# A change to a kernel

A Trainium2 kernel in raw Bass for eight cores. Each change is traced through the code before it is run; then its result is given, and at the end why.

## The inputs

From the reference program:

~~~python
kernel_name = 'mk_conv_attn_hybrid_d2_conv_nchw96_83e6d9'
~~~

The reference program's inputs, by name, type and shape, before any split over the cores:

~~~text
x: float32 [8, 96, 56, 56]
L0_conv_w_qkv: float32 [288, 96]
L0_conv_b_qkv: float32 [288]
L0_conv_w_dm: float32 [49, 64, 7, 7]
L0_conv_b_dm: float32 [49]
L0_conv_bias_table: float32 [49, 3]
L0_conv_w_proj: float32 [96, 96]
L0_conv_b_proj: float32 [96]
L1_attn_Wqkv: float32 [96, 288]
L1_attn_bqkv: float32 [288]
L1_attn_Wff: float32 [96, 96]
L1_attn_bff: float32 [96]
L1_ffn_W1: float32 [384, 96]
L1_ffn_b1: float32 [384]
L1_ffn_W2: float32 [96, 384]
L1_ffn_b2: float32 [96]
~~~

## The kernel

This version passes the check below. Parts that the changes do not touch are left out, as marked.

~~~python
import concourse.bass as bass
from concourse import mybir
from contextlib import ExitStack
F32, F32R, BF16 = mybir.dt.float32, mybir.dt.float32r, mybir.dt.bfloat16
F16, F8 = mybir.dt.float16, mybir.dt.float8e5
ALU = mybir.AluOpType
ACT = mybir.ActivationFunctionType
AX = mybir.AxisListType
CORES = 8
C, H, W = 96, 56, 56
N = H * W
NH, HD, WIN = 3, 32, 7
NO = WIN * WIN
PAD = WIN // 2
HP, WP = H + 2 * PAD, W + 2 * PAD
CA = C + 1
ROWS2 = H // 2
ROWP = HP // 2
NP = 7
TILES = 15
PN = ROWP * TILES
XN = HP * TILES
MN = ROWS2 * (W // 4)
YT = 4
ZERO, HALF, TWO, MTWO, ONE, MONE, INF = range(NP)
# ... lines 26 to 34 stand in the diff
KDVE = (MTWO, MONE, INF)
KACT = (ZERO, HALF, TWO, ONE)
LAST_EV = 8
LAST_LG = 3
T = 4
# ... lines 40 to 42 left out
T = 4
QW = T + WIN - 1
NQ = QW * QW
NB1 = W // T
NB = NB1 * NB1
HB = NB // 2
UNITS = NH * 4
SEG, LEAD = 131, 30
NCH = 7
CP = N // NCH
CB = NB // NCH
SR = CP // W + 2 * PAD
VR = 6
QUADS = NB // 4
ZG = 4
ZSUB = [(0, 2), (2, 4), (4, 6), (6, 7)]
STRIPS = 5
PT = CP // 4
# ... lines 61 to 64 left out
AV = (("value_sum", 0, 0), ("windows", 0, 2), ("windows", 0, 3), ("project", 1), ("tok_split", 2),
      ("value_sum", 0, 1), ("tok_n", 2), ("residual", 1), ("windows", -1, 0), ("value_sum", 0, 2), ("tok_t", 1),
      ("value_sum", 0, 3), ("windows", -1, 1), ("gram", 2))
ONCE = {0: [("soft_max", UNITS - 2)], 1: [("soft_exp", UNITS - 2)], 2: [("probs", UNITS - 2)],
        3: [("soft_max", UNITS - 1)], 4: [("soft_exp", UNITS - 1), ("strip", 5)], 6: [("probs", UNITS - 1)],
        8: [("strip", 6)]}
SLOT = (("ln2_n", 1), ("attn", 0), ("hidden", 2, 0), ("ln2", 0), ("q_bf16", 1), ("hidden", 2, 1),
        ("hidden", 2, 2), ("ffn_out", 3), ("xq", 1), ("ffn_bias", 3))
# ... lines 73 to 87 stand in the diff
            out.append(("conv", h, k, 0))
# ... lines 89 to 108 stand in the diff
                out.append(("prep", prep))
                prep += 1
            if h == NH - 1 and k == 6:
                out.append(("windows", 0))
# ... lines 113 to 126 stand in the diff
                    out.append((what, t, *m))
    out.append(("gram_sum",))
    out += [("chain", c) for c in range(CHAIN)]
    for k in range(NCH + 3):
        for what, behind, *m in SLOT:
            if what == "attn":
# ... lines 133 to 137 left out
def build(nc, x_d, w_qkv, b_qkv, w_dm, b_dm, table, w_proj, b_proj, wqkv1, bqkv1, wff, bff,
          w1, b1, w2, b2, out_d):
    ctx = ExitStack()
    with ctx:
        def sb(name, shape, dt=F32):
            return ctx.enter_context(nc.sbuf_tensor(name, shape, dt))
# ... lines 144 to 155 stand in the diff
        hid_ps, y_ps = (PS[5], PS[4], PS[1]), PS[2]
        ident = sb("ident", [128, 128])
        identb = sb("identb", [128, 128], BF16)
        x1 = sb("x1", [C, N])
        xp = sb("xp", [CA, HP * WP])
        ws = sb("ws", [128, 1576])
        lg = sb("lg", [2 * NO, T, MN])
        ev = sb("ev", [2 * NO, 7, MN])
        ex = sb("ex", [HB, 2, 8, NO])
        exw = sb("exw", [HB, 4, T * (SEG + 1)])
        ah = sb("ah", [128, NB, NH * T * T], F16)
# ... lines 167 to 173 stand in the diff
        wpt = sb("wpt", [C, C])
        ph = sb("ph", [CA, NH, C])
        bo = sb("bo", [2 * NO, NH]); bdm = sb("bdm", [2 * NO, 1])
        bp = sb("bp", [C, 1])
        gmat = sb("gmat", [C, C])
# ... lines 179 to 187 left out
        with ExitStack() as conv_ctx:
            dx = conv_ctx.enter_context(nc.sbuf_tensor("dx", [128, 6, PN], F32))
            gx = conv_ctx.enter_context(nc.sbuf_tensor("gx", [128, 4, PN], F32))
            rx = conv_ctx.enter_context(nc.sbuf_tensor("rx", [128, 2, PN], F32))
            pl = conv_ctx.enter_context(nc.sbuf_tensor("pl", [128, NP, PN], F32))
# ... lines 193 to 222 left out
        s_b1q = ws[:, 1232:1233].bitcast(F8)[:, 0:FF]
        s_b2q = ws[0:C, 1233:1234].bitcast(F8)[:, 0:1]
        s_w1b = ws[:, 1240:1384].bitcast(BF16).rearrange("p (m c) -> p m c", m=FF)
        s_w2b = ws[0:C, 1384:1576].bitcast(BF16)
# ... lines 227 to 252 stand in the diff
         attn_mm, t1_ok, t1_t, q8_ok, qb_ok, xq_t, xq_ok,
         hid_mm, h16_ok, h16b_ok, h16c_ok, h8_ok, y_mm, y16_ok, y16b_ok, o_ok, out_ok0, out_ok1) = \
            [S[n] for n in names.split()]
        out_ok, x_in = (out_ok0, out_ok1), (x_in0, x_in1)
        N_CONST_GN, N_CONST_QK, N_CONST, N_WIN, N_ALL = 3, 9, 15, 17, 20
        xp_v = xp[:, :].rearrange("p (r c) -> p r c", c=WP)
        x1_rows = x1[:, :].rearrange("p (r c) -> p r c", c=W)
        XN_ROWS = ((0, 32), (32, H))
# ... lines 261 to 277 stand in the diff
            flat = exw[:, slot * 2 + vy, 0:T * (SEG + 1)]
            return flat.rearrange("p (x s) -> p x s", s=SEG + 1)[:, :, LEAD:LEAD + WIN * QW]\
                .rearrange("p x (i j) -> p x i j", j=QW)[:, :, :, 0:WIN]
        def unit(g):
            return g // 2 % 2, g // 4, g % 2
        def lt_bank(g):
            return PS[6] if g % 2 and g < UNITS - 2 else PS[3]
# ... lines 285 to 287 left out
        def probs_v(t, g, vy):
            half, h, a = unit(g)
            n0 = h * T * T + (2 * a + vy) * T
# ... lines 291 to 299 left out
        def run(stages):
            for what, *a in ORDER:
                if what in stages:
                    stages[what](*a)
        block = ctx.enter_context(nc.Block())
        @block.sync
        def _(e):
# ... lines 307 to 315 left out
            for dst, src in (
# ... lines 317 to 326 left out
                e.dma_start(dst, src, allow_slow_non_contiguous=True).then_inc(w_in, 16)
# ... lines 328 to 334 left out
        def _(e):
            made = [0]
            def const(ins):
                ins.then_inc(const_ok, 1)
                made[0] += 1
                e.wait_ge(const_ok, made[0])
# ... lines 341 to 350 left out
            const(e.affine_select(out=ident[:, :], in_=ident[:, :], compare_op=ALU.not_equal, fill=1.0, base=0,
                                  pattern=[[-1, 128]], channel_multiplier=1))
            const(e.memset(mhalf[:, :], -0.5))
            e.memset(xp[:, 0:PAD * WP + PAD], 0.0)
            e.memset(xp[:, (HP - PAD) * WP - PAD:HP * WP], 0.0)
            const(e.memset(bass.AP(xp, PAD * WP + PAD + W, [[HP * WP, CA], [WP, H - 1], [1, 2 * PAD]]), 0.0))
# ... lines 357 to 372 stand in the diff
                    const(e.memset(vh[:, :, :, CA:128], 0.0))
                    const(e.memset(vl[:, :, :, CA:128], 0.0))
                    assert made[0] == N_WIN
                elif 1 < t < STRIPS:
                    e.wait_ge(conv_ok, NP * NH)
                elif t >= STRIPS:
                    e.wait_ge(win_ok, 7 * (t - STRIPS + 1))
                src = bass.AP(xp, 2 * T * t * WP, [[HP * WP, CA], [T, NB1], [WP, SR], [1, QW]])
                dst = strip_buf[t % STRIPS].rearrange("p (b y x) -> p b y x", y=SR, x=QW)
                e.tensor_copy(dst, src).then_inc(strip_ok, 1)
# ... lines 383 to 387 left out
            def rstd(n):
                e.wait_ge(mv_ok, n + 1)
                e.tensor_scalar(trs[:, n % 2, :], tmv[:, n % 2, :, 1], 1e-5, None, ALU.add).then_inc(eps_ok, 1)
                e.wait_ge(eps_ok, n + 1)
                e.tensor_tensor(trs[:, n % 2, :], trs[:, n % 2, :], mhalf[0:PT, :], ALU.pow).then_inc(trs_ok, 1)
# ... lines 393 to 396 left out
            def ffn_out(t):
# ... lines 398 to 400 left out
                e.tensor_tensor(xo[:, t % 2, :], x1[:, t * CP:(t + 1) * CP], y16, ALU.add).then_inc(o_ok, 1)
            run({"strip": strip_part, "tok_t": rstd, "tok_split": tok_split,
                 "ln2": lambda t: rstd(NCH + t), "ffn_out": ffn_out})
        @block.tensor
# ... lines 405 to 430 stand in the diff
                if h == 0:
# ... lines 432 to 439 stand in the diff
                                    xp_v[:, 2 * r0 + f:2 * r1:2, :], start=True, stop=True)
                last.then_inc(raw_mm, 1)
            def conv(h, k, part):
                gg = product(h, k)
                if part == 0:
# ... lines 445 to 457 stand in the diff
                        last = e.matmul(conv_bank(gg), wt[:, weight(k, part), y * 2 * NO:(y + 1) * 2 * NO], rhs,
                                        start=(part == 0 and y == 0 and term == 0),
                                        stop=(part == GROUPS[k] - 1 and y == YT - 1 and term == 2))
                if part == GROUPS[k] - 1:
                    last.then_inc(conv_ok, 1)
            def prep(n):
                b = prep_ps
                if n == 0:
                    e.wait_ge(w_in, 16 * NW)
                    e.wait_ge(const_ok, N_CONST)
# ... lines 468 to 485 left out
            def soft_max(g):
                e.wait_ge(lg_ok, LAST_LG * (g // 4 + 1))
                e.wait_ge(ev_free, len(KDVE) * (g // 4 + 1))
                if g == UNITS - 1:
                    e.wait_ge(al_ok, 2 * g)
                elif g >= 2:
                    e.wait_ge(al_ok, 2 * g - 2)
                for x in range(T):
                    last = e.transpose(lt_bank(g)[0:HB, x * 2 * NO:(x + 1) * 2 * NO], lg_v(g, x),
                                       ident[0:2 * NO, 0:2 * NO])
# ... lines 496 to 501 stand in the diff
                    o0 = LEAD - QW * (2 * (g % 2) + vy)
                    for px in range(T):
                        o = px * SEG + o0
                        last = e.transpose(probs_bank(g, vy)[0:NQ, px:T * (HB - 1) + px + 1:T],
                                           exw[:, g % 2 * 2 + vy, o:o + NQ], ident[0:HB, 0:HB])
                    last.then_inc(pt_ok, 1)
            def windows(q):
                t = q // 7
                if q % 7 == 0:
                    strip_wait(e, t)
# ... lines 512 to 520 stand in the diff
                    by, bx = (4 * q + b) // NB1 - 2 * t, (4 * q + b) % NB1
                    o = (bx * SR + T * by) * QW
                    last = e.transpose(win_ps[q % 3][0:NQ, b * CA:(b + 1) * CA],
                                       strip_buf[t % STRIPS][:, o:o + NQ], ident[0:CA, 0:CA])
                last.then_inc(win_ok, 1)
            def value_sum(zg):
# ... lines 527 to 529 left out
                e.wait_ge(al_ok, 2 * UNITS if 4 * q1 > HB else 2 * UNITS - 4)
# ... lines 531 to 534 left out
                for q in range(q0, q1):
                    for b in range(4):
                        blk = 4 * q + b
                        o = (blk - 4 * q0) * NH * T * T
                        for n, (a, v) in enumerate(((ah, vh), (al, vh), (ah, vl))):
                            last = e.matmul(z_ps[zg % 2][:, o:o + NH * T * T], v[:, q % VR, b, :],
                                            a[0:NQ, blk, :], start=(n == 0), stop=(n == 2))
# ... lines 542 to 548 stand in the diff
                    last = e.matmul(proj_ps[0:C, 0:CP], ph[:, h, :], zv[:, :, h * T * T:(h + 1) * T * T],
                                    start=(h == 0), stop=(h == NH - 1))
                last.then_inc(proj_ok, 1)
            def to_tokens(bank, t):
                for k in range(4):
                    last = e.transpose(bank[0:PT, k * C:(k + 1) * C],
                                       x1[:, t * CP + k * PT:t * CP + (k + 1) * PT], ident[0:C, 0:C])
                return last
            def tok_transpose(t):
                e.wait_ge(x1_ok, t + 1)
                e.wait_ge(tok_ok, t)
                e.wait_ge(al_ok, 2 * UNITS)
                to_tokens(tok1_ps, t).then_inc(tok_t, 1)
            def gram(t):
# ... lines 563 to 568 left out
                for k in range(4):
                    for n, (a, b) in enumerate(((0, 0), (0, 1), (1, 0))):
                        last = e.matmul(gram_ps[:, 0:CA], thl[:, t % 2, k, a, :], thl[:, t % 2, k, b, 0:CA],
                                        start=(t == 0 and k == 0 and n == 0),
                                        stop=(t == NCH - 1 and k == 3 and n == 2))
                last.then_inc(gram_ok, 1)
# ... lines 575 to 592 left out
            def xq_part(t):
                e.wait_ge(qb_ok, t + 1)
                for k in range(4):
                    last = e.transpose(token_ps[t % 2][0:C, k * PT // 2:(k + 1) * PT // 2].bitcast(BF16),
                                       qb[:, k, :], identb[0:PT, 0:PT])
                last.then_inc(xq_t, 1)
# ... lines 599 to 606 left out
            def ffn_out(t):
                e.wait_ge(h8_ok, FF * (t + 1))
                e.wait_ge(y16_ok, t)
                for m in range(FF):
                    last = e.matmul(y_ps[0:C, 0:CP], w2t[:, m, :], h8[:, t % 2, m, :],
                                    start=(m == 0), stop=(m == FF - 1))
                last.then_inc(y_mm, 1)
            run({"w": weights, "raw": raw, "conv": conv, "prep": prep, "soft_max": soft_max, "probs": probs, "windows": windows,
                 "value_sum": value_sum, "project": project, "tok_t": tok_transpose, "gram": gram, "chain": chain,
                 "attn": attn, "ln2": ln2, "xq": xq_part, "hidden": hidden, "ffn_out": ffn_out})
        @block.scalar
        def _(e):
            def copy(out, in_):
# ... lines 620 to 633 stand in the diff
                    scaled(wch[:, weight(k, grp), :], wt_bank(k, grp), GSCALE[k]).then_inc(wch_ok, 1)
            def raw(h, n):
# ... lines 636 to 642 stand in the diff
                    .then_inc(raw_ok, 1)
            def qk(h, k):
                gg = product(h, k)
                e.wait_ge(xf_ok, XF_OPS * h + XF_READY[k])
                if h:
                    e.wait_ge(conv_ok, gg - NP + 1)
                copy(qkh[:, k, :], pl[:, k, :]).then_inc(qk_hi, 1)
            def evac(h, k):
                if k in KACT:
                    e.wait_ge(conv_ok, product(h, k) + 1)
                    e.wait_ge(ev_ok, LAST_EV * h)
                    if k == ONE:
                        e.wait_ge(ev_free, len(KDVE) * h + 1)
                    slot = {ZERO: 0, HALF: 1, TWO: 2, ONE: 2}[k]
                    copy(ev[:, slot, :], conv_bank(product(h, k))).then_inc(ev_act, 1)
            def quantise():
                e.wait_ge(w_in, 16 * NW)
# ... lines 660 to 671 stand in the diff
                for vy in range(2):
                    e.wait_ge(pt_ok, 2 * g + vy + 1)
                    copy(probs_v(ah, g, vy), probs_ps(g, vy)).then_inc(ah_ok, 1)
            def windows(q):
                e.wait_ge(win_ok, q + 1)
                if q == 0:
                    e.wait_ge(const_ok, N_WIN)
                if q >= VR:
                    e.wait_ge(z_mm, group_of_quad(q - VR) + 1)
                copy(vh[:, q % VR, :, 0:CA], win_v(q)).then_inc(vh_ok, 1)
            def value_sum(zg):
# ... lines 683 to 686 left out
                n0, n1 = (4 * NH * T * T * b for b in ZSUB[sub])
                copy(z_sb[:, t % 2, n0:n1], z_ps[zg % 2][0:CA, 0:n1 - n0]).then_inc(z_ok, 1)
            def tok_split(t):
# ... lines 690 to 692 left out
                else:
                    e.wait_ge(const_ok, N_ALL)
                copy(thl[:, t % 2, :, 0, 0:CA], tok[:, t % 2, :, :]).then_inc(th_ok, 1)
            def gram(t):
                e.wait_ge(gram_ok, t + 1)
                copy(zx[0:CA, t * CP:(t + 1) * CP], tok_t_ps[0:CA, 0:CP]).then_inc(xt_t, 1)
            def q_bf16(t):
                e.wait_ge(q8_ok, t + 1)
                e.wait_ge(xq_t, t)
                copy(qb[:, :, :], q8[:, :, :]).then_inc(qb_ok, 1)
            def xq_part(t):
# ... lines 704 to 706 left out
                copy(xq[t % 2], token_ps[t % 2][0:C, 0:CP // 2].bitcast(BF16)).then_inc(xq_ok, 1)
            def hidden(t, m):
# ... lines 709 to 712 left out
                copy(h, hid_ps[m][:, 0:CP]).then_inc(h16_ok, 1)
                if m < FF - 1:
                    e.wait_ge(h16_ok, f + 1)
                    e.activation(h, h, ACT.Relu, bias=b1q[:, m:m + 1]).then_inc(h16b_ok, 1)
            def ffn_out(t):
# ... lines 718 to 729 stand in the diff
                last = e.bn_stats(gst[:, k, :], x1[:, k * CP:(k + 1) * CP])
            last.then_inc(gst_ok, 1)
# ... lines 732 to 745 stand in the diff
            e.wait_ge(wqk_pe, 1)
            e.tensor_scalar(wqk[0:C, :, 0:HD], PS[6][0:C, 0:C].rearrange("p (h o) -> p h o", h=NH), scale,
                            None, ALU.mult).then_inc(wqk_ok, 1)
            e.wait_ge(wqk_pe, 2)
            e.tensor_copy(wqk[0:C, :, HD:2 * HD], PS[7][0:C, 0:C].rearrange("p (h o) -> p h o", h=NH))\
             .then_inc(wqk_ok, 1)
            e.wait_ge(gn_rs, 1)
            for r0, r1 in XN_ROWS:
                e.tensor_scalar(xp_v[0:C, PAD + r0:PAD + r1, PAD:PAD + W], x1_rows[:, r0:r1, :], gdv[:, 0:1],
                                gdv[:, 3:4], ALU.subtract, ALU.mult).then_inc(xn_ok, 1)
            mixes = [0]
            def mixed(out, a, by, b):
                if mixes[0]:
                    e.wait_ge(comb_ok, mixes[0])
# ... lines 760 to 793 stand in the diff
                    n = weight(k, grp)
                    e.wait_ge(wch_ok, n + 1)
                    e.scalar_tensor_tensor(wcl[:, n, :], wt_bank(k, grp), GSCALE[k], wch[:, n, :].bitcast(F32),
                                           ALU.mult, ALU.subtract).then_inc(wcl_ok, 1)
            steps = [0]
            def stepped(out, a, by, b):
                if steps[0]:
                    e.wait_ge(xf_ok, steps[0])
                steps[0] += 1
                e.scalar_tensor_tensor(out, a, by, b, ALU.mult, ALU.add).then_inc(xf_ok, 1)
            def flat(t, a, b):
                return t[:, a:b, :].rearrange("p s n -> p (s n)")
            def transform(h, step):
# ... lines 807 to 816 stand in the diff
                    stepped(pl[:, MTWO, :], rx[:, 0, :], -2.0, rx[:, 1, :])
                elif step == 2:
                    stepped(flat(dx, 1, 4), flat(dx, 1, 4), -4.0, flat(dx, 3, 6))
                    stepped(flat(rx, 0, 2), flat(dx, 1, 3), -0.5, flat(dx, 2, 4))
                    stepped(pl[:, ONE, :], rx[:, 0, :], 1.0, rx[:, 1, :])
# ... lines 822 to 828 left out
            def bias():
                e.wait_ge(w_in, 16 * NW)
                e.tensor_scalar(bo[:, :], bo[:, :], bdm[:, 0:1], None, ALU.add).then_inc(bias_ok, 1)
            def quantise():
                e.wait_ge(w_in, 16 * NW)
# ... lines 834 to 856 left out
            def qk(h, k):
                e.wait_ge(qk_hi, product(h, k) + 1)
                e.tensor_tensor(qkl[:, k, :], pl[:, k, :], qkh[:, k, :].bitcast(F32), ALU.subtract).then_inc(qk_lo, 1)
            def evac(h, k):
# ... lines 861 to 866 left out
                n0, n1 = LAST_EV * h, len(KDVE) * h
                e.wait_ge(conv_ok, product(h, k) + 1)
                if k == MTWO:
                    e.wait_ge(ev_act, len(KACT) * h + 3)
                    e.tensor_tensor(c, e2, m, ALU.add).then_inc(ev_ok, 1)
                    e.tensor_tensor(d, e2, m, ALU.subtract).then_inc(ev_free, 1)
                    e.wait_ge(ev_ok, n0 + 1)
                    e.tensor_tensor(v0, c, eh, ALU.add).then_inc(ev_ok, 1)
                    e.wait_ge(ev_free, n1 + 1)
                    e.scalar_tensor_tensor(v1, d, 4.0, eh, ALU.mult, ALU.add).then_inc(ev_ok, 1)
                    e.wait_ge(ev_ok, n0 + 2)
                    e.tensor_tensor(v0, v0, e0, ALU.add).then_inc(ev_ok, 1)
                    e.scalar_tensor_tensor(c, c, 16.0, eh, ALU.mult, ALU.add).then_inc(ev_ok, 1)
                    e.wait_ge(ev_ok, n0 + 3)
                    e.scalar_tensor_tensor(d, d, 64.0, eh, ALU.mult, ALU.add).then_inc(ev_ok, 1)
                elif k == MONE:
                    e.wait_ge(ev_act, len(KACT) * h + 4)
                    e.wait_ge(bias_ok, 1)
                    e.wait_ge(ev_ok, n0 + 4)
# ... lines 886 to 891 stand in the diff
                    e.scalar_tensor_tensor(lg[:, 1, :], v1, 0.5, e1, ALU.mult, ALU.add).then_inc(lg_ok, 1)
                    e.scalar_tensor_tensor(lg[:, 2, :], c, 0.25, a, ALU.mult, ALU.add).then_inc(lg_ok, 1)
                    e.scalar_tensor_tensor(d, d, 0.125, e1, ALU.mult, ALU.add).then_inc(ev_ok, 1)
                else:
                    e.wait_ge(ev_ok, n0 + 8)
                    e.tensor_tensor(lg[:, 3, :], d, m, ALU.add).then_inc(ev_free, 1)
            def soft_max(g):
# ... lines 899 to 917 stand in the diff
                    e.tensor_tensor(probs_v(al, g, vy), probs_ps(g, vy), probs_v(ah, g, vy), ALU.subtract)\
                     .then_inc(al_ok, 1)
            def windows(q):
                e.wait_ge(vh_ok, q + 1)
                e.tensor_tensor(vl[:, q % VR, :, 0:CA], win_v(q), vh[:, q % VR, :, 0:CA], ALU.subtract)\
                 .then_inc(vl_ok, 1)
            def residual(t):
                e.wait_ge(proj_ok, t + 1)
                e.wait_ge(xb_ok, 1)
                for br in range(2):
# ... lines 928 to 930 left out
                    last = e.tensor_tensor(rows, pv, rows, ALU.add)
                last.then_inc(x1_ok, 1)
            def token_stats(n, bank):
                for k in range(4):
                    last = e.bn_stats(tst[:, n % 2, k, :], bank[0:PT, k * C:(k + 1) * C])
                last.then_inc(st_ok, 1)
                e.wait_ge(st_ok, n + 1)
                for k in range(4):
                    last = e.bn_aggr(tmv[:, n % 2, k, :], tst[:, n % 2, k, :])
                last.then_inc(mv_ok, 1)
            def normalise(n, bank, out, done, **kw):
                e.wait_ge(trs_ok, n + 1)
                for k in range(4):
                    last = e.tensor_scalar(out[:, k, 0:C], bank[0:PT, k * C:(k + 1) * C], tmv[:, n % 2, k, 0:1],
                                           trs[:, n % 2, k:k + 1], ALU.subtract, ALU.mult, **kw)
                last.then_inc(done, 1)
# ... lines 947 to 1002 left out
def kernel(**inputs):
# ... lines 1004 to 1008 left out
    for name in _INS:
# ... lines 1010 to 1013 left out
        args.append(nc.dram_tensor(f"in_{name}", shape, mybir.dt.from_np(a.dtype), kind="ExternalInput").ap())
    args.append(nc.dram_tensor("out_0", (1, C, H, W), F32, kind="ExternalOutput").ap())
# ... lines 1016 to 1018 left out
~~~

## The check

Each version is built for the chip and then run in the instruction-level simulator with its race detector on. The run must end, and the outputs must be finite and agree with the reference within bounds. A version can fail by a data race, a semaphore race, a deadlock, NaN or inf, wrong values, a read of memory that it has not written, or a refusal by the build. The simulator fills memory that was never written with NaN and refuses most reads of bytes that still belong to an earlier tile.

## Change 1, to the kernel above

~~~diff
--- before.py
+++ after.py
@@ -26,9 +26,10 @@
 GROUPS = (2, 2, 2, 2, 2, 2, 1)
 GSCALE = (-1.0 / 2, 32.0 / 45, 1.0 / 36, -1.0 / 60, -1.0 / 3, 1.0 / 9, 1.0)
 XF_OPS = 12
-XF_READY = (3, 2, 5, 6, 9, 10, 12)
+XF_READY = (6, 5, 8, 9, 12, 13, 15)
 XF_FREE = (2, 4, 6, 7)
-COMB_READY = {HALF: 5, TWO: 10, MTWO: 12, ONE: 17, MONE: 19}
+COMB_READY = {HALF: 4, TWO: 8, MTWO: 10, ONE: 14, MONE: 16}
+EXP_HEADS = 2
 RAW = ((0, 8), (8, 16), (16, 24), (24, 31))
 KH = 2 * HD
 WSLOTS = 8
@@ -73,15 +74,19 @@
 def group_of_quad(q):
     return q // 7 * ZG + (q % 7) // 2
 def order():
-    out = [("single", ZERO), ("w", ZERO)] + [("raw", 0, n) for n in range(4)] + [("comb", HALF), ("xf", 0, 0), ("qk", 0, 0)]
-    out += [("w", HALF), ("qk", 0, 1)]
-    early = {(0, 0): [("comb", TWO), ("xf", 0, 1)], (0, 1): [("comb", MTWO)], (0, 2): [("comb", ONE)],
-             (0, 3): [("comb", MONE)], (0, 5): [("xf", 1, 0)], (0, 6): [("xf", 1, 1)],
-             (1, 5): [("xf", 2, 1)]}
-    late = {(0, 1): [("xf", 0, 2)], (0, 2): [("xf", 0, 3), ("bias",), ("single", INF)], (0, 3): [("raw", 1, 0), ("raw", 1, 1)],
-            (0, 4): [("raw", 1, 2), ("raw", 1, 3)], (0, 6): [("xf", 1, 2)], (1, 0): [("xf", 1, 3)],
-            (1, 2): [("raw", 2, 0), ("raw", 2, 1)], (1, 3): [("raw", 2, 2), ("raw", 2, 3)], (1, 4): [("xf", 2, 0)],
-            (1, 6): [("xf", 2, 2)], (2, 0): [("xf", 2, 3)], (2, 4): [("strip", 0), ("strip", 1)]}
+    out = [("single",), ("comb", HALF), ("w", ZERO)] + [("raw", 0, n) for n in range(4)]
+    out += [("xf", 0, 0), ("qk", 0, 0), ("w", HALF), ("qk", 0, 1), ("comb", TWO)]
+    early = {(0, 0): [("xf", 0, 1)], (0, 1): [("xf", 0, 2)], (0, 2): [("xf", 0, 3)], (0, 5): [("xf", 1, 0)],
+             (1, 0): [("xf", 1, 1)], (1, 5): [("xf", 2, 0)], (2, 0): [("xf", 2, 1)]}
+    late = {(0, 0): [("comb", MTWO)], (0, 1): [("comb", ONE)], (0, 2): [("comb", MONE), ("bias",)],
+            (0, 3): [("raw", 1, 0), ("raw", 1, 1)], (0, 4): [("raw", 1, 2), ("raw", 1, 3)],
+            (1, 1): [("xf", 1, 2)], (1, 4): [("xf", 1, 3)], (2, 1): [("xf", 2, 2)], (2, 4): [("xf", 2, 3)],
+            (2, 5): [("strip", 0), ("strip", 1)]}
+    mid = {(1, 2): [("raw", 2, 0)], (1, 3): [("raw", 2, 2)]}
+    soft = {(1, 0): ("soft_max", 0), (1, 1): ("soft_exp", 0), (2, 0): ("soft_max", 1), (2, 1): ("soft_exp", 1),
+            (3, 0): ("soft_max", 2), (3, 1): ("soft_exp", 2), (4, 0): ("soft_exp", 3)}
+    soft2 = {(2, 0): ("probs", 0), (3, 0): ("probs", 1), (3, 1): ("soft_max", 3), (4, 0): ("probs", 2),
+             (4, 1): ("probs", 3)}
     prep = 0
     for h in range(NH):
         for k in range(NP):
@@ -89,20 +94,26 @@
             out += early.get((h, k), [])
             if h or k:
                 out.append(("evac", h - (k == 0), (k - 1) % NP))
-            if h and k < 4:
-                out.append(("soft_max", 4 * h - 4 + k))
-            if GROUPS[k] == 2:
-                out.append(("conv", h, k, 1))
+            for part in range(2):
+                if part and GROUPS[k] == 2:
+                    out += mid.get((h, k), [])
+                    out.append(("conv", h, k, 1))
+                for table in (soft, soft2):
+                    if h and (k, part) in table:
+                        what, u = table[k, part]
+                        out.append((what, 4 * h - 4 + u))
             ahead = NP * h + k + 2
             if h == 0 and k + 2 < NP:
                 out.append(("w", k + 2))
+            if ("xf", h, 3) in late.get((h, k), []) or ("xf", h, 2) in late.get((h, k), []):
+                out += late[h, k]
             if ahead < NP * NH:
                 out.append(("qk", *divmod(ahead, NP)))
-            out += late.get((h, k), [])
-            if h and k < 4:
-                out.append(("soft_exp", 4 * h - 4 + k))
-            if h and 1 <= k < 5:
-                out.append(("probs", 4 * h - 5 + k))
+            if ("xf", h, 3) not in late.get((h, k), []) and ("xf", h, 2) not in late.get((h, k), []):
+                out += late.get((h, k), [])
+            if (h, k) in mid:
+                what, hh, n = mid[h, k][0]
+                out.append((what, hh, n + 1))
             if h == 1 and k == 0:
                 out.append(("quantise",))
             elif h and prep < 11:
@@ -113,14 +124,14 @@
     out += [("evac", NH - 1, INF)]
     out += [("strip", t) for t in range(2, 5)]
     g = UNITS - 4
-    out += [("soft_max", g), ("soft_max", g + 1), ("windows", 1), ("soft_exp", g), ("probs", g), ("windows", 2), ("windows", 3),
-            ("soft_exp", g + 1), ("probs", g + 1)]
+    out += [("windows", 1), ("windows", 2), ("soft_max", g), ("soft_max", g + 1), ("windows", 3), ("soft_exp", g),
+            ("windows", 4), ("probs", g), ("soft_exp", g + 1), ("windows", 5), ("probs", g + 1)]
     for k in range(NCH + 2):
         for what, behind, *m in AV:
             t = k - behind
             if 0 <= t < NCH:
                 if what == "windows":
-                    out += [("windows", t * 7 + q) for q in range(*ZSUB[m[0]]) if t * 7 + q >= 4]
+                    out += [("windows", t * 7 + q) for q in range(*ZSUB[m[0]]) if t * 7 + q >= 6]
                 elif what == "value_sum":
                     out += [("value_sum", t * ZG + m[0])] + ONCE.get(t * ZG + m[0], [])
                 else:
@@ -144,12 +155,12 @@
         x_img = x_d.rearrange("b c h w -> (b c) (h w)")
         out_img = out_d.rearrange("b c h w -> (b c) (h w)")
         PS = [ctx.enter_context(nc.psum_tensor(f"bank{b}", [128, 512], F32)) for b in range(8)]
-        conv_ps = (PS[0], PS[1])
-        raw_ps = (PS[2], PS[5])
+        conv_ps = (PS[0], PS[1], PS[5])
+        raw_ps, gn_ps = (PS[2], PS[0], PS[1]), PS[5]
         wt_ps = (PS[3], PS[4])
         pt_ps = PS[4]
         prep_ps = PS[7]
-        win_ps, z_ps = (PS[2], PS[1], PS[0]), PS[6:8]
+        win_ps, z_ps = (PS[2], PS[0], PS[1]), PS[6:8]
         proj_ps, tok1_ps, gram_ps = PS[5], PS[3], PS[4]
         tok_t_ps = PS[5]
         token_ps, attn_ps = (PS[3], PS[0]), (PS[6], PS[7])
@@ -167,7 +178,7 @@
         al = sb("al", [128, NB, NH * T * T], F16)
         gst = sb("gst", [C, NCH, 6]); gmv = sb("gmv", [C, 2]); gdv = sb("gdv", [C, 4])
         tst = sb("tst", [PT, 2, 4, 6]); tmv = sb("tmv", [PT, 2, 4, 2]); trs = sb("trs", [PT, 2, 4])
-        mx = sb("mx", [HB, 2, 8]); sm = sb("sm", [HB, 2, 8]); rs = sb("rs", [HB, 8])
+        mx = sb("mx", [HB, 2, 8]); sm = sb("sm", [HB, 2, 8]); rs = sb("rs", [HB, 2, 8])
         mhalf = sb("mhalf", [128, 4])
         wqk = sb("wqk", [CA, NH, 2 * HD])
         wv = sb("wv", [C, CA])
@@ -227,26 +238,27 @@
         dm_n = KH * WIN
         s_ah = ah[:, :, :].rearrange("p b n -> p (b n)").bitcast(F32)
         s_raw = s_ah[0:NO, 0:dm_n * WIN]
-        s_mix = s_ah[:, dm_n * WIN:dm_n * WIN + 3 * KH * WIN].rearrange("p (k y c) -> p k y c", k=3, c=KH)
-        s_w = al[:, :, :].rearrange("p b n -> p (b n)").bitcast(F32)[:, 0:WSLOTS * KH * (WIN + 2)]
-        s_w = s_w.rearrange("p (k n) -> p k n", k=WSLOTS)
+        s_ring = s_ah[0:NO, 0:WSLOTS * KH * (WIN + 2)].rearrange("p (k n) -> p k n", k=WSLOTS)
+        s_tap = al[:, :, :].rearrange("p b n -> p (b n)").bitcast(F32)[0:NO, 0:WIN * KH * (WIN + 2)]
+        s_tap = s_tap.rearrange("p (k n) -> p k n", k=WIN)
+        s_mix = lg[0:NO, :, :].rearrange("p x n -> p (x n)")[:, 0:3 * dm_n].rearrange("p (k n) -> p k n", k=3)
         names = """
-         x_in0 x_in1 w_dm_in w_qk_in w_in const_ok dm_pad_ok wqk_pe wqk_ok wt_pe wch_ok wcl_ok one_ok comb_ok
+         x_in0 x_in1 w_dm_in w_qk_in w_in const_ok dm_pad_ok wqk_pe wqk_ok wt_pe wch_ok wcl_ok tap_ok ring_ok comb_ok
          quant_ok quant_ok2 prep_pe prep_ok bias_ok
          gst_ok gn_st gn_mm gn_mean gn_var gn_var2 geps_ok gn_rs xn_ok xb_ok raw_mm raw_ok xf_ok
          qk_hi qk_lo conv_ok ev_act ev_free ev_ok lg_ok
-         lt_ok mx_ok ex_ok rs_ok exw_ok pt_ok ah_ok al_ok
+         lt_ok mx_ok sub_ok ex_ok sm_ok rs_ok exw_ok exw1_ok pt_ok ah_ok al_ok
          strip_ok win_ok vh_ok vl_ok z_mm z_ok proj_ok x1_ok
          tok_t st_ok mv_ok eps_ok trs_ok tok_ok th_ok tl_ok gram_ok xt_t
          gs_ok chain_mm chain_ok
          attn_mm t1_ok t1_t q8_ok qb_ok xq_t xq_ok
          hid_mm h16_ok h16b_ok h16c_ok h8_ok y_mm y16_ok y16b_ok o_ok out_ok0 out_ok1"""
         S = {n: ctx.enter_context(nc.semaphore(n)) for n in names.split()}
-        (x_in0, x_in1, w_dm_in, w_qk_in, w_in, const_ok, dm_pad_ok, wqk_pe, wqk_ok, wt_pe, wch_ok, wcl_ok, one_ok, comb_ok,
+        (x_in0, x_in1, w_dm_in, w_qk_in, w_in, const_ok, dm_pad_ok, wqk_pe, wqk_ok, wt_pe, wch_ok, wcl_ok, tap_ok, ring_ok, comb_ok,
          quant_ok, quant_ok2, prep_pe, prep_ok, bias_ok,
          gst_ok, gn_st, gn_mm, gn_mean, gn_var, gn_var2, geps_ok, gn_rs, xn_ok, xb_ok, raw_mm, raw_ok, xf_ok,
          qk_hi, qk_lo, conv_ok, ev_act, ev_free, ev_ok, lg_ok,
-         lt_ok, mx_ok, ex_ok, rs_ok, exw_ok, pt_ok, ah_ok, al_ok,
+         lt_ok, mx_ok, sub_ok, ex_ok, sm_ok, rs_ok, exw_ok, exw1_ok, pt_ok, ah_ok, al_ok,
          strip_ok, win_ok, vh_ok, vl_ok, z_mm, z_ok, proj_ok, x1_ok,
          tok_t, st_ok, mv_ok, eps_ok, trs_ok, tok_ok, th_ok, tl_ok, gram_ok, xt_t,
          gs_ok, chain_mm, chain_ok,
@@ -261,17 +273,28 @@
         def product(h, k):
             return NP * h + k
         def raw_bank(n):
-            return raw_ps[n % 2]
+            return raw_ps[n] if n < len(raw_ps) else raw_ps[0]
         def conv_bank(gg):
-            return conv_ps[gg % 2][0:2 * NO, 0:MN]
+            return conv_ps[gg % 3][0:2 * NO, 0:MN]
+        def conv_released(e, gg):
+            h, k = divmod(gg, NP)
+            if k in KACT:
+                e.wait_ge(ev_act, len(KACT) * h + KACT.index(k) + 1)
+            else:
+                e.wait_ge(ev_free, len(KDVE) * h + KDVE.index(k) + 1)
         def weight(k, grp):
             return 2 * k + grp
-        def tap(x):
-            return s_raw.rearrange("p (c y x) -> p y c x", y=WIN, x=WIN)[:, :, :, x]
-        def mix(n):
-            return s_mix[0:NO, n, :, :]
+        def tap(x0, x1):
+            return s_tap[:, x0:x1, KH:KH * (WIN + 1)]
+        def mix(n0, n1):
+            return s_mix[:, n0:n1, :]
+        def turned(k, grp):
+            if k in (ZERO, INF):
+                return s_tap[:, 3 if k == INF else 4 * grp, :]
+            return s_ring[:, (2 * (k - HALF) + grp) % WSLOTS, :]
         def combined(k, grp):
-            return s_w[0:NO, weight(k, grp) % WSLOTS, KH:KH * (WIN + 1)].rearrange("p (y c) -> p y c", c=KH)
+            n = (2 * (k - HALF) + grp) % WSLOTS
+            return s_ring[:, n:n + 1, KH:KH * (WIN + 1)]
         def wt_bank(k, grp):
             return wt_ps[weight(k, grp) % 2][:, 0:YT * 2 * NO]
         def diagonal(slot, vy):
@@ -357,16 +380,18 @@
             const(e.memset(xp_v[C:CA, PAD:PAD + H, PAD:PAD + W], 1.0))
             const(e.memset(bass.AP(pl, INF * PN + TILES - 1, [[NP * PN, 128], [TILES, ROWP]]), 0.0))
             assert made[0] == N_CONST_QK
-            e.wait_ge(gn_var2, 1)
-            e.tensor_scalar(gdv[:, 3:4], gdv[:, 3:4], 1e-5, None, ALU.add).then_inc(geps_ok, 1)
-            e.wait_ge(geps_ok, 1)
-            e.tensor_tensor(gdv[:, 3:4], gdv[:, 3:4], mhalf[0:C, 0:1], ALU.pow).then_inc(gn_rs, 1)
             const(e.memset(exw[:, :, :], 0.0))
             const(e.tensor_copy(identb[:, :], ident[:, :]))
             const(e.memset(mask[:, :], float(LD) ** -0.5))
             blocks(mask, LD)
             const(e.memset(bfr[0:C, :], 0.0))
             assert made[0] == N_CONST
+            e.wait_ge(gn_var2, 1)
+            e.tensor_scalar(gdv[:, 3:4], gdv[:, 3:4], 1e-5, None, ALU.add).then_inc(geps_ok, 1)
+            e.wait_ge(geps_ok, 1)
+            e.tensor_tensor(gdv[:, 3:4], gdv[:, 3:4], mhalf[0:C, 0:1], ALU.pow).then_inc(gn_rs, 1)
+            e.wait_ge(tap_ok, 3)
+            e.memset(s_ring.rearrange("p k (y c) -> p k y c", c=KH)[:, :, 0:WIN + 2:WIN + 1, :], 0.0).then_inc(ring_ok, 1)
             def strip_part(t):
                 if t == 0:
                     e.wait_ge(qk_lo, NP * NH)
@@ -405,26 +430,27 @@
         def _(e):
             e.wait_ge(const_ok, N_CONST_GN)
             e.wait_ge(gn_st, 1)
-            e.matmul(raw_ps[1][0:C, 0:1], gmat[:, :], gmv[:, 0:1], start=True, stop=True).then_inc(gn_mm, 1)
+            e.matmul(gn_ps[0:C, 0:1], gmat[:, :], gmv[:, 0:1], start=True, stop=True).then_inc(gn_mm, 1)
             e.wait_ge(gn_var, 1)
-            e.matmul(raw_ps[1][0:C, 0:1], gmat[:, :], gdv[:, 2:3], start=True, stop=True).then_inc(gn_mm, 1)
+            e.matmul(gn_ps[0:C, 0:1], gmat[:, :], gdv[:, 2:3], start=True, stop=True).then_inc(gn_mm, 1)
             e.wait_ge(const_ok, N_CONST_QK)
             e.wait_ge(w_qk_in, 16 * 3)
             for m in range(2):
                 e.transpose(PS[6 + m][0:C, 0:C], s_qkv[:, m, :], ident[0:C, 0:C]).then_inc(wqk_pe, 1)
             def weights(k):
                 if k in (ZERO, INF):
-                    e.wait_ge(one_ok, 1 if k == ZERO else 2)
+                    e.wait_ge(tap_ok, 1 if k == ZERO else 2)
                     e.wait_ge(dm_pad_ok, 1)
                 else:
                     e.wait_ge(comb_ok, COMB_READY[k])
+                    e.wait_ge(ring_ok, 1)
                 for grp in range(GROUPS[k]):
                     n = weight(k, grp)
                     if n >= 2:
                         e.wait_ge(wcl_ok, n - 1)
                     for yy in range(2 * YT):
                         last = e.transpose(wt_bank(k, grp)[:, yy * NO:(yy + 1) * NO],
-                                           s_w[0:NO, n % WSLOTS, yy * KH:yy * KH + 2 * KH], ident[0:NO, 0:NO])
+                                           turned(k, grp)[:, yy * KH:yy * KH + 2 * KH], ident[0:NO, 0:NO])
                     last.then_inc(wt_pe, 1)
             def raw(h, n):
                 g = 4 * h + n
@@ -432,8 +458,8 @@
                     e.wait_ge(wqk_ok, 3)
                     e.wait_ge(gn_var2, 1)
                     e.wait_ge(xn_ok, 1 if n < 2 else 2)
-                if g >= 2:
-                    e.wait_ge(raw_ok, g - 1)
+                if g >= 3:
+                    e.wait_ge(raw_ok, g if h else 1)
                 r0, r1 = RAW[n]
                 for f in range(2):
                     last = e.matmul(raw_bank(g)[64 * f:64 * f + 64, 0:(r1 - r0) * WP], wqk[:, h, :],
@@ -445,13 +471,8 @@
                     if h == 0:
                         e.wait_ge(wcl_ok, weight(k, GROUPS[k] - 1) + 1)
                     e.wait_ge(qk_lo, gg + 1)
-                    if k >= 2:
-                        if k - 2 in KACT:
-                            e.wait_ge(ev_act, len(KACT) * h + KACT.index(k - 2) + 1)
-                        else:
-                            e.wait_ge(ev_free, len(KDVE) * h + KDVE.index(k - 2) + 1)
-                    elif h:
-                        e.wait_ge(ev_free, len(KDVE) * (h - 1) + KDVE.index(k + NP - 2) + 1)
+                    if gg >= 3:
+                        conv_released(e, gg - 3)
                 for y in range(YT):
                     for term, (wt, src) in enumerate(((wch, qkh), (wch, qkl), (wcl, qkh))):
                         rhs = bass.AP(src, k * PN + y * TILES + part, [[NP * PN, 128], [TILES, 2], [2 * TILES, NB1], [1, NB1]])
@@ -496,6 +517,7 @@
                 last.then_inc(lt_ok, 1)
             def probs(g):
                 e.wait_ge(exw_ok, g + 1)
+                e.wait_ge(exw1_ok, g + 1)
                 if g:
                     e.wait_ge(al_ok, 2 * g - 1)
                 for vy in range(2):
@@ -512,9 +534,9 @@
                 if q == 0:
                     e.wait_ge(raw_ok, 4 * NH)
                 elif q == 1:
-                    e.wait_ge(ev_free, len(KDVE) * NH - 1)
+                    conv_released(e, NP * NH - 3)
                 elif q == 2:
-                    e.wait_ge(ev_free, len(KDVE) * NH)
+                    conv_released(e, NP * NH - 2)
                 else:
                     e.wait_ge(vl_ok, q - 2)
                 for b in range(4):
@@ -542,7 +564,7 @@
                 last.then_inc(z_mm, 1)
             def project(t):
                 e.wait_ge(z_ok, ZG * (t + 1))
-                e.wait_ge(raw_ok, 4 * NH)
+                conv_released(e, NP * NH - 1)
                 e.wait_ge(xt_t, max(t - 1, 0))
                 zv = z_sb[:, t % 2, :].rearrange("p (b n) -> p b n", b=CB)
                 for h in range(NH):
@@ -620,14 +642,13 @@
                 return e.activation(out, in_, ACT.Copy)
             def scaled(out, in_, by):
                 return e.activation(out, in_, ACT.Copy, scale=by)
-            def single(k):
-                if k == ZERO:
-                    e.wait_ge(w_dm_in, 16)
-                    copy(combined(ZERO, 0), tap(0))
-                    copy(combined(ZERO, 1), tap(4)).then_inc(one_ok, 1)
-                else:
-                    e.wait_ge(wt_pe, weight(INF, 0) - WSLOTS + 1)
-                    copy(combined(INF, 0), tap(3)).then_inc(one_ok, 1)
+            def single():
+                src = s_raw.rearrange("p (c y x) -> p x y c", y=WIN, x=WIN)
+                dst = s_tap.rearrange("p x (y c) -> p x y c", c=KH)[:, :, 1:WIN + 1, :]
+                e.wait_ge(w_dm_in, 16)
+                copy(dst[:, 0:5:4], src[:, 0:5:4]).then_inc(tap_ok, 1)
+                copy(dst[:, 1:4], src[:, 1:4]).then_inc(tap_ok, 1)
+                copy(dst[:, 5:7], src[:, 5:7]).then_inc(tap_ok, 1)
             def weights_high(k):
                 for grp in range(GROUPS[k]):
                     e.wait_ge(wt_pe, weight(k, grp) + 1)
@@ -636,7 +657,7 @@
                 g = 4 * h + n
                 e.wait_ge(raw_mm, g + 1)
                 if h and n == 0:
-                    e.wait_ge(xf_ok, XF_OPS * h)
+                    e.wait_ge(xf_ok, XF_OPS * h + 3)
                 r0, r1 = RAW[n]
                 src = bass.AP(raw_bank(g), 0, [[512, 128], [1, 6], [WP, r1 - r0], [T, TILES]])
                 copy(dx[:, :, r0 * TILES:r1 * TILES].rearrange("p s (r n) -> p s r n", n=TILES), src)\
@@ -660,12 +681,27 @@
                 e.wait_ge(xn_ok, len(XN_ROWS))
                 e.activation(x1[:, :], x1[:, :], ACT.Identity, bias=bp[:, 0:1]).then_inc(xb_ok, 1)
             def soft_max(g):
-                e.wait_ge(mx_ok, g + 1)
-                e.wait_ge(exw_ok, max(g - 1, 0))
-                for n in range(8):
-                    last = e.activation(ex[:, g % 2, n, :], lt_bank(g)[0:HB, n * NO:(n + 1) * NO], ACT.Exp,
-                                        bias=mx[:, g % 2, n:n + 1], accum_out=sm[:, g % 2, n:n + 1])
+                if g < 4 * EXP_HEADS:
+                    e.wait_ge(mx_ok, g + 1)
+                    e.wait_ge(exw_ok, max(g - 1, 0))
+                    e.wait_ge(exw1_ok, max(g - 1, 0))
+                    for n in range(8):
+                        last = e.activation(ex[:, g % 2, n, :], lt_bank(g)[0:HB, n * NO:(n + 1) * NO], ACT.Exp,
+                                            bias=mx[:, g % 2, n:n + 1])
+                else:
+                    e.wait_ge(sub_ok, g - 4 * EXP_HEADS + 1)
+                    last = e.activation(ex[:, g % 2, :, :], ex[:, g % 2, :, :], ACT.Exp)
                 last.then_inc(ex_ok, 1)
+            def soft_exp(g):
+                e.wait_ge(rs_ok, g + 1)
+                if g == 0:
+                    e.wait_ge(const_ok, N_CONST)
+                e.wait_ge(pt_ok, max(2 * g - 2, 0))
+                dst = diagonal(g % 2, 1)
+                for px in range(T):
+                    last = e.activation(dst[:, px], ex[:, g % 2, 2 * px, :].rearrange("p (i j) -> p i j", j=WIN),
+                                        ACT.Copy, scale=rs[:, g % 2, 2 * px:2 * px + 1])
+                last.then_inc(exw1_ok, 1)
             def probs(g):
                 if g == 0:
                     e.wait_ge(wcl_ok, 2 * NP - 1)
@@ -718,12 +754,12 @@
                 e.wait_ge(y_mm, t + 1)
                 e.wait_ge(o_ok, t)
                 copy(y16, y_ps[0:C, 0:CP]).then_inc(y16_ok, 1)
-            run({"single": single, "w": weights_high, "raw": raw, "qk": qk, "evac": evac, "quantise": quantise, "soft_max": soft_max, "probs": probs,
+            run({"single": single, "w": weights_high, "raw": raw, "qk": qk, "evac": evac, "quantise": quantise, "soft_max": soft_max, "soft_exp": soft_exp, "probs": probs,
                  "windows": windows, "value_sum": value_sum, "tok_split": tok_split, "gram": gram, "q_bf16": q_bf16,
                  "xq": xq_part, "hidden": hidden, "ffn_out": ffn_out})
         @block.vector
         def _(e):
-            e.memset(s_w[0:NO, :, :].rearrange("p k (y c) -> p k y c", c=KH)[:, :, 0:WIN + 2:WIN + 1, :], 0.0).then_inc(dm_pad_ok, 1)
+            e.memset(s_tap.rearrange("p k (y c) -> p k y c", c=KH)[:, :, 0:WIN + 2:WIN + 1, :], 0.0).then_inc(dm_pad_ok, 1)
             for k in range(NCH):
                 if k in (0, NCH // 2):
                     e.wait_ge(x_in[k // 3], 16)
@@ -732,14 +768,14 @@
             e.wait_ge(gst_ok, 1)
             e.bn_aggr(gmv[:, :], gst[:, :, :]).then_inc(gn_st, 1)
             e.wait_ge(gn_mm, 1)
-            e.tensor_copy(gdv[:, 0:1], raw_ps[1][0:C, 0:1]).then_inc(gn_mean, 1)
+            e.tensor_copy(gdv[:, 0:1], gn_ps[0:C, 0:1]).then_inc(gn_mean, 1)
             e.wait_ge(gn_mean, 1)
             e.tensor_tensor(gdv[:, 1:2], gmv[:, 0:1], gdv[:, 0:1], ALU.subtract).then_inc(gn_mean, 1)
             e.wait_ge(gn_mean, 2)
             e.scalar_tensor_tensor(gdv[:, 2:3], gdv[:, 1:2], gdv[:, 1:2], gmv[:, 1:2], ALU.mult, ALU.add)\
              .then_inc(gn_var, 1)
             e.wait_ge(gn_mm, 2)
-            e.tensor_copy(gdv[:, 3:4], raw_ps[1][0:C, 0:1]).then_inc(gn_var2, 1)
+            e.tensor_copy(gdv[:, 3:4], gn_ps[0:C, 0:1]).then_inc(gn_var2, 1)
             scale = float(HD) ** -0.5
             e.wait_ge(w_qk_in, 16 * 3)
             e.tensor_scalar(wqk[C:CA, :, 0:HD], wqk[C:CA, :, 0:HD], scale, None, ALU.mult).then_inc(wqk_ok, 1)
@@ -760,34 +796,18 @@
                 mixes[0] += 1
                 e.scalar_tensor_tensor(out, a, by, b, ALU.mult, ALU.add).then_inc(comb_ok, 1)
             def combine(k):
-                if weight(k, 1) >= WSLOTS:
-                    e.wait_ge(wt_pe, weight(k, 1) - WSLOTS + 1)
+                first, by = {HALF: (0.25, 0.5), TWO: (4.0, 2.0), MTWO: (4.0, -2.0), ONE: (1.0, 1.0),
+                             MONE: (1.0, -1.0)}[k]
+                if k in (HALF, TWO, ONE):
+                    e.wait_ge(tap_ok, 3)
+                    mixed(mix(0, 2), tap(2, 4), first, tap(0, 2))
+                    mixed(mix(2, 3), tap(6, 7), first, tap(4, 5))
                 if k == HALF:
-                    e.wait_ge(w_dm_in, 16)
-                    a, b = combined(k, 0), combined(k, 1)
-                    mixed(a, tap(3), 0.5, tap(2))
-                    mixed(b, tap(6), 0.5, tap(5))
-                    mixed(a, a, 0.5, tap(1))
-                    mixed(b, b, 0.5, tap(4))
-                    mixed(a, a, 0.5, tap(0))
-                elif k == TWO:
-                    mixed(mix(0), tap(2), 4.0, tap(0))
-                    mixed(mix(1), tap(3), 4.0, tap(1))
-                    mixed(mix(2), tap(6), 4.0, tap(4))
-                    mixed(combined(k, 0), mix(1), 2.0, mix(0))
-                    mixed(combined(k, 1), tap(5), 2.0, mix(2))
-                elif k == MTWO:
-                    mixed(combined(k, 0), mix(1), -2.0, mix(0))
-                    mixed(combined(k, 1), tap(5), -2.0, mix(2))
-                elif k == ONE:
-                    mixed(mix(0), tap(2), 1.0, tap(0))
-                    mixed(mix(1), tap(3), 1.0, tap(1))
-                    mixed(mix(2), tap(6), 1.0, tap(4))
-                    mixed(combined(k, 0), mix(1), 1.0, mix(0))
-                    mixed(combined(k, 1), tap(5), 1.0, mix(2))
-                else:
-                    mixed(combined(k, 0), mix(1), -1.0, mix(0))
-                    mixed(combined(k, 1), tap(5), -1.0, mix(2))
+                    e.wait_ge(ring_ok, 1)
+                elif 2 * (k - HALF) >= WSLOTS:
+                    e.wait_ge(wt_pe, weight(k - WSLOTS // 2, 1) + 1)
+                mixed(combined(k, 0), mix(1, 2), by, mix(0, 1))
+                mixed(combined(k, 1), tap(5, 6), by, mix(2, 3))
                 assert mixes[0] == COMB_READY[k]
             def weights_low(k):
                 for grp in range(GROUPS[k]):
@@ -807,10 +827,12 @@
                 if h:
                     e.wait_ge(qk_lo, NP * (h - 1) + XF_FREE[step])
                 if step == 0:
-                    e.wait_ge(raw_ok, 4 * h + 4)
-                    stepped(flat(gx, 0, 4), flat(dx, 0, 4), -1.0, flat(dx, 2, 6))
-                    stepped(flat(pl, ZERO, HALF + 1), flat(gx, 0, 2), -4.0, flat(gx, 2, 4))
-                    stepped(pl[:, ZERO, :], pl[:, ZERO, :], -0.5, pl[:, HALF, :])
+                    for r0, r1, n in (((0, 16, 2), (16, ROWP, 4)) if h == 0 else ((0, ROWP, 4),)):
+                        e.wait_ge(raw_ok, 4 * h + n)
+                        c = slice(r0 * TILES, r1 * TILES)
+                        stepped(gx[:, 0:4, c], dx[:, 0:4, c], -1.0, dx[:, 2:6, c])
+                        stepped(pl[:, ZERO:HALF + 1, c], gx[:, 0:2, c], -4.0, gx[:, 2:4, c])
+                        stepped(pl[:, ZERO, c], pl[:, ZERO, c], -0.5, pl[:, HALF, c])
                 elif step == 1:
                     stepped(flat(rx, 0, 2), flat(gx, 1, 3), -0.5, flat(gx, 2, 4))
                     stepped(pl[:, TWO, :], rx[:, 0, :], 2.0, rx[:, 1, :])
@@ -886,6 +908,7 @@
                     e.scalar_tensor_tensor(a, m, bh, e1, ALU.add, ALU.add).then_inc(ev_ok, 1)
                     e.scalar_tensor_tensor(e1, e1, bh, m, ALU.add, ALU.subtract).then_inc(ev_free, 1)
                     e.wait_ge(lt_ok, 4 * h)
+                    e.wait_ge(comb_ok, COMB_READY[MONE])
                     e.wait_ge(ev_ok, n0 + 7)
                     e.tensor_tensor(lg[:, 0, :], v0, a, ALU.add).then_inc(lg_ok, 1)
                     e.wait_ge(ev_free, n1 + 2)
@@ -899,19 +922,25 @@
                 e.wait_ge(lt_ok, g + 1)
                 lt = lt_bank(g)[0:HB, 0:8 * NO].rearrange("p (x o) -> p x o", o=NO)
                 e.tensor_reduce(mx[:, g % 2, :], lt, axis=AX.X, op=ALU.max, negate=True).then_inc(mx_ok, 1)
+                if g >= 4 * EXP_HEADS:
+                    e.wait_ge(mx_ok, g + 1)
+                    e.wait_ge(exw_ok, g - 1)
+                    e.wait_ge(exw1_ok, g - 1)
+                    e.tensor_tensor(ex[:, g % 2, :, :], lt, mx[:, g % 2, :].unsqueeze(2).to_broadcast([HB, 8, NO]),
+                                    ALU.add).then_inc(sub_ok, 1)
             def soft_exp(g):
                 e.wait_ge(ex_ok, g + 1)
-                e.reciprocal(rs[:, :], sm[:, g % 2, :]).then_inc(rs_ok, 1)
+                e.tensor_reduce(sm[:, g % 2, :], ex[:, g % 2, :, :], axis=AX.X, op=ALU.add).then_inc(sm_ok, 1)
+                e.wait_ge(sm_ok, g + 1)
+                e.wait_ge(exw1_ok, max(g - 1, 0))
+                e.reciprocal(rs[:, g % 2, :], sm[:, g % 2, :]).then_inc(rs_ok, 1)
                 e.wait_ge(rs_ok, g + 1)
                 if g == 0:
                     e.wait_ge(const_ok, N_CONST)
                 e.wait_ge(pt_ok, max(2 * g - 2, 0))
-                for vy in range(2):
-                    last = e.tensor_tensor(
-                        diagonal(g % 2, vy),
-                        ex[:, g % 2, 1 - vy:8:2, :].rearrange("p x (i j) -> p x i j", j=WIN),
-                        rs[:, 1 - vy:8:2].unsqueeze(2).unsqueeze(3).to_broadcast([HB, T, WIN, WIN]), ALU.mult)
-                last.then_inc(exw_ok, 1)
+                e.tensor_tensor(diagonal(g % 2, 0), ex[:, g % 2, 1:8:2, :].rearrange("p x (i j) -> p x i j", j=WIN),
+                                rs[:, g % 2, 1:8:2].unsqueeze(2).unsqueeze(3).to_broadcast([HB, T, WIN, WIN]),
+                                ALU.mult).then_inc(exw_ok, 1)
             def probs(g):
                 for vy in range(2):
                     e.wait_ge(ah_ok, 2 * g + vy + 1)
~~~

### Trace

1. The diff, hunk by hunk.
 - Constants: `XF_READY` rises by 3, `COMB_READY` becomes 4/8/10/14/16, and `EXP_HEADS` is 2.
 - `order()`: `early` and `late` are rewritten. `mid` adds `raw` 2,0 in (1,2) and `raw` 2,2 in (1,3). `soft` and `soft2` are new; the tail `windows` now number 1 to 5, so AV starts at 6.
 - Banks: conv uses PS0, PS1, PS5; raw uses PS2, PS0, PS1, then PS2; `gn_ps` is PS5; `win_ps` is reordered.
 - `rs` is doubled. `s_ring` lies in `ah` over `s_raw`, `s_tap` in `al`, `s_mix` in `lg`.
 - Semaphores: `one_ok` goes; `tap_ok`, `ring_ok`, `sub_ok`, `sm_ok`, `exw1_ok` come.
 - GpSimd: the rstd lines move later, and a ring memset is added.
 - PE: weights use `turned`; raw, conv, probs, windows and project waits change.
 - ACT: three tap copies, a raw wait of `XF_OPS * h + 3`, a split exp, and a new `soft_exp`.
 - DVE: `combine` is rewritten, `transform` step 0 is split for h 0, `lg` gets a guard, and softmax gets a subtract and a sum.

2. Staging sizes. `s_ring` takes 8*576 = 4608 fp32 and `s_tap` 7*576 = 4032; `ah` and `al` each hold 196*48/2 = 4704. `s_mix` takes 3*448 = 1344 of the 1568 in `lg`. All fit.

3. Does the ring overwrite `s_raw` too early? GpSimd does `e.wait_ge(tap_ok, 3)` before its memset, and `combine` waits for `tap_ok` 3 and for `ring_ok`. All three ACT copies have then read `s_raw`. Closed. The pads of `s_tap` come from the DVE memset counted by `dm_pad_ok`, which both ZERO and INF await.

4. Ring slots: HALF 0,1; TWO 2,3; MTWO 4,5; ONE 6,7; MONE 0,1 again. MONE waits for `wt_pe` >= weight(1,1)+1 = 4, the end of HALF's transposes. Arithmetic: HALF group 0 is tap0 + 0.5 tap1 + 0.25 tap2 + 0.125 tap3, equal to the old Horner form. Counts are 4, 8, 10, 14, 16. The write of `lg[:, 0, :]` over `s_mix` waits for `COMB_READY[MONE]`. All agree.

5. Raw banks: g 0,1,2 use PS2, PS0, PS1. g 3 returns to PS2 after `raw_ok` 1; g >= 4 waits for `raw_ok` >= g. Conv product 0 in PS0 waits for `qk_lo` 1, which follows `xf_ok` 6 and so `raw_ok` 4; PS0 and PS1 are then evacuated. Products from 3 on wait through `conv_released(e, gg - 3)`. PS5's groupnorm reads end before `gn_var2`, which PE awaits in raw. No conflict here.

6. Transform counts. For h 0, step 0 makes 6 increments, then steps 1, 2, 3 make 3, 4, 2 (from the spacing of `XF_READY`), 15 in all. For h 1, steps 0 to 3 end at 18, 21, 25 and 27. qk(1, ZERO) wants 12+6 = 18, which matches. ACT's raw for head 1 wants 12+3 = 15, all of head 0; for head 2 it wants 24+3 = 27, all of head 1.

7. Is 27 reachable where `raw` 2,0 now stands? The line is
 `if h and n == 0:` / `e.wait_ge(xf_ok, XF_OPS * h + 3)`.
 Head 1's steps stand in the order at: step 0 early (0,5), step 1 early (1,0), step 2 late (1,1), step 3 late (1,4). `mid` puts ("raw", 2, 0) before conv(1, 2, 1), inside iteration (1,2). Up to that point DVE has passed steps 0 to 2, so `xf_ok` is 25.

8. Can DVE run ahead to step 3 while ACT stands at 27? At the end of iteration (1,2), `ahead` is 7+2+2 = 11, so ("qk", 1, 4) is appended. `mid` comes earlier in that iteration, so on ACT qk(1,4) follows raw(2,0). DVE's `qk` does `e.wait_ge(qk_hi, product(h, k) + 1)`, that is `qk_hi` >= 12. ACT has issued qk up to product 10, (1,3), at the end of (1,1), so `qk_hi` is 11. The twelfth increment is behind ACT's wait for 27.

 DVE reaches ("xf", 1, 3) only in (1,4), after qk(1,4) in (1,2) and qk(1,5) in (1,3). The cycle is: ACT raw(2,0) waits for `xf_ok` 27; DVE xf(1,3) stands behind qk(1,4); DVE qk(1,4) waits for ACT's qk(1,4), behind raw(2,0). The Trainium skill's PSUM page states that the ScalarE and VectorE queues are strict FIFO, so neither can overtake.

9. Does another engine raise `xf_ok`? The only printed increment is in DVE's `stepped`. The hidden lines of steps 2 and 3 cannot supply it: the unchanged `XF_OPS = 12` and spacing place INF's last increment in step 3. Moving `late` ahead of qk when it holds ("xf", h, 3) acts only in (1,4), too late. The first raw move is safe by contrast: ("raw", 1, 0) is late in (0,3), after xf(0,3) early in (0,2).

10. Head 0 staging before that: comb MTWO late (0,0) precedes w 3 in (0,1); ONE late (0,1) precedes w 4 in (0,2); MONE late (0,2) precedes w 5 in (0,3). qk(0,2) follows xf(0,1). The run gets through head 0.

11. Softmax units reached before the stop: soft_max(0) waits for `lg_ok` 3 and `ev_free` 3, both raised by evac(0,INF) placed before it. For exw, DVE writes diagonal 0 and ACT diagonal 1, different rows; `probs` awaits both counters. `rs` has two slots, and its overwrite awaits `exw1_ok` >= g-1. For g >= 8, `ex` is overwritten only after `exw_ok` and `exw1_ok` reach g-1. No race shows here.

12. Weighing: data placement, banks and new semaphores hold on the printed lines. The one fault is the placement of `raw` 2,0 before xf(1,3), against a wait for all 27 increments. It is met on every schedule, midway through head 1. The forecast is a hang with ACT waiting for `xf_ok` 27 at 25 and DVE for `qk_hi` 12 at 11.

Verdict before the run: it deadlocks (chance of passing: 4 in 100).

### Result

The version deadlocked.

~~~text
DeadlockException: Deadlock detected!
simulate(): machine quiescent with 30 timeline(s) still parked — deadlock:
  core 0 I-133: parked on SemWait { wait: SyncWait { sync_type: semaphore, id: 134, ant_name: Some("qk_lo"), wait_mode: sem_ge_imm, wait_value: Some(21), wait_reg: None }, receive_overhead_ns: 35 }
  core 0 I-2658: parked on SemWait { wait: SyncWait { sync_type: semaphore, id: 132, ant_name: Some("xf_ok"), wait_mode: sem_ge_imm, wait_value: Some(27), wait_reg: None }, receive_overhead_ns: 8 }
  core 0 I-3529: parked on SemWait { wait: SyncWait { sync_type: semaphore, id: 133, ant_name: Some("qk_hi"), wait_mode: sem_ge_imm, wait_value: Some(12), wait_reg: None }, receive_overhead_ns: 7 }
[cut]
~~~

## Trying a fix

Steps 7 and 8 found this: I-2658 is ACT's `raw` 2,0 at `xf_ok` 27, I-3529 is DVE's `qk` (1,4) at `qk_hi` 12. I-133, `qk_lo` 21, is the GpSimd strip waiting downstream; the rest is cut. ("xf", 1, 3) must precede `mid` of (1,2).

~~~diff
--- before.py
+++ after.py
@@ -78,8 +78,8 @@
     out += [("xf", 0, 0), ("qk", 0, 0), ("w", HALF), ("qk", 0, 1), ("comb", TWO)]
     early = {(0, 0): [("xf", 0, 1)], (0, 1): [("xf", 0, 2)], (0, 2): [("xf", 0, 3)], (0, 5): [("xf", 1, 0)],
-             (1, 0): [("xf", 1, 1)], (1, 5): [("xf", 2, 0)], (2, 0): [("xf", 2, 1)]}
+             (1, 0): [("xf", 1, 1)], (1, 2): [("xf", 1, 3)], (1, 5): [("xf", 2, 0)], (2, 0): [("xf", 2, 1)]}
     late = {(0, 0): [("comb", MTWO)], (0, 1): [("comb", ONE)], (0, 2): [("comb", MONE), ("bias",)],
             (0, 3): [("raw", 1, 0), ("raw", 1, 1)], (0, 4): [("raw", 1, 2), ("raw", 1, 3)],
-            (1, 1): [("xf", 1, 2)], (1, 4): [("xf", 1, 3)], (2, 1): [("xf", 2, 2)], (2, 4): [("xf", 2, 3)],
+            (1, 1): [("xf", 1, 2)], (2, 1): [("xf", 2, 2)], (2, 4): [("xf", 2, 3)],
             (2, 5): [("strip", 0), ("strip", 1)]}
     mid = {(1, 2): [("raw", 2, 0)], (1, 3): [("raw", 2, 2)]}
~~~

DVE now reaches step 3 of head 1 after `qk` (1,3), which ACT issues before `raw` 2,0, so `xf_ok` gets to 27 without `qk_hi` 12. Step 3 needs only `qk_lo` 7, all of head 0, and the step order and counts stay. `xf` 2,0 in (1,5) still follows all four `raw` parts. The risk is a later fault, in the tail or the split softmax, that the hang hid; none shows in the printed lines. Chance of passing: 83 in 100.

The patched version passed the check.

The run confirms that the placement of ("xf", 1, 3) was the fault, and it shows no later one; the patched version was not run on a chip. It is a cure: no wait is lowered. It gives up the late place of that one step. "must precede `mid` of (1,2)" is too strict: on DVE the step has to precede `("qk", 1, 4)`, at the end of (1, 2), while the wait asks for 27.

## Why change 1 failed

An engine's wait is met only if the missing increments do not stand, on another engine, behind work that the waiting engine has yet to issue. The rule comes from `order()`, the waits and the strict FIFO queues of the Trainium skill. Before the change ("xf", 1, 3) stood late in (1, 0), ahead of ("raw", 2, 0) in (1, 2). By strict FIFO a chip would hang too (not run).

The trace in hindsight. Steps 7 and 8 decided it. Step 11 is false in "both raised by evac(0,INF)": the three `lg_ok` increments stand in the `k == MONE` branch, and only the third `ev_free` comes from INF. Step 9 has two slips: `late` holds ("xf", h, 3) in (2, 4) too, not only in (1, 4), and ("raw", 1, 0) was not moved, since it is late in (0, 3) before and after the change. None of these touches the outcome. Step 6 took the sizes of steps 2 and 3 partly from the spacing of `XF_READY`, since lines are left out. The pass fits its total, because the unchanged wait for all of head 1 is met once step 3 stands earlier. The doubt of step 9, another source of `xf_ok`, is settled: the wait stayed parked in the failing version.

To carry over. When a change moves an operation earlier in a shared order list, or moves the work it waits for later, recompute the count its wait asks for at the new place, and check that the missing increments are not queued behind something that this same engine must still issue.
